# Moving the halo-row masking of z and the second bf16 part of the kernel weights from VectorE to ScalarE in the last phase

A Trainium2 kernel in raw Bass, reviewed for correctness before it was run.

## The reference

~~~python
import numpy as np
import jax
import jax.numpy as jnp
def _softmax(x, axis=-1):
    return jax.nn.softmax(x, axis=axis)
def _gelu(x):
    return jax.nn.gelu(x, approximate=True)
def _silu(x):
    return jax.nn.silu(x)
def _sigmoid(x):
    return jax.nn.sigmoid(x)
def _layernorm(x, axis=-1, eps=1e-5):
    m = jnp.mean(x, axis=axis, keepdims=True)
    v = jnp.var(x, axis=axis, keepdims=True)
    return (x - m) / jnp.sqrt(v + eps)
def _scatter_add(tgt, idx, src, axis=0):
    return tgt.at[idx].add(src)
def _segment_sum(src, seg, n):
    return jax.ops.segment_sum(src, seg, n)
kernel_name = 'mk_conv_preact_d2_conv_nchw64_c01b0d'
def setup_inputs(seed: int = 0):
    np.random.seed(seed)
    _w = jnp.asarray
    def _rec_inputs():
        import jax
        import jax.numpy as jnp
        _gk = jax.random.key(seed)
        x = -0.0003929 + 0.9999 * jax.random.normal(jax.random.fold_in(_gk, 1), (4, 64, 256, 256), jnp.float32)
        return x
    x = _rec_inputs()
    def _L0_conv_setup():
        import jax, jax.numpy as jnp
        import numpy as np
        PATCH = 8
        def _to_patches(t):
            b, c, H, W = t.shape
            t = t.reshape(b, c, H // PATCH, PATCH, W // PATCH, PATCH)
            return t.transpose(0, 1, 2, 4, 3, 5)
        def _from_patches(t):
            b, c, h, w, p1, p2 = t.shape
            return t.transpose(0, 1, 2, 4, 3, 5).reshape(b, c, h * p1, w * p2)
        key = jax.random.key(seed)
        ks = jax.random.split(key, 8)
        dim = 64
        hid = dim * 6
        x = jax.random.normal(ks[0], (4, dim, 256, 256), dtype=jnp.float32)
        w_hidden = jax.random.normal(ks[1], (hid, dim), dtype=jnp.float32) * 0.05
        b_hidden = jax.random.normal(ks[2], (hid,), dtype=jnp.float32) * 0.02
        w_dw = jax.random.normal(ks[3], (hid, 3, 3), dtype=jnp.float32) * 0.1
        b_dw = jax.random.normal(ks[4], (hid,), dtype=jnp.float32) * 0.02
        w_proj = jax.random.normal(ks[5], (dim, dim * 2), dtype=jnp.float32) * 0.05
        b_proj = jax.random.normal(ks[6], (dim,), dtype=jnp.float32) * 0.02
        ln_w = jnp.ones((dim * 2,), dtype=jnp.float32)
        ln_b = jnp.zeros((dim * 2,), dtype=jnp.float32)
        return {'x': x, 'w_hidden': w_hidden, 'b_hidden': b_hidden, 'w_dw': w_dw, 'b_dw': b_dw, 'w_proj': w_proj, 'b_proj': b_proj, 'ln_w': ln_w, 'ln_b': ln_b}
    _L0_conv_all = _L0_conv_setup()
    _L0_conv_in = {k: v for k, v in _L0_conv_all.items() if k in ('w_hidden', 'b_hidden', 'w_dw', 'b_dw', 'w_proj', 'b_proj', 'ln_w', 'ln_b', )}
    del _L0_conv_all
    def _L1_conv_setup():
        import jax, jax.numpy as jnp
        import numpy as np
        BN_EPS = 1e-05
        def _involution(x, w_reduce, b_reduce, bn_gamma, bn_beta, w_span, b_span):
            B, C, H, W = x.shape
            xp = jnp.pad(x, ((0, 0), (0, 0), (1, 1), (1, 1)))
            patches = jnp.stack([xp[:, :, i:i + H, j:j + W] for i in range(3) for j in range(3)], axis=2)
            r = jnp.einsum('oc,bchw->bohw', w_reduce, x) + b_reduce[None, :, None, None]
            mu = r.mean(axis=(0, 2, 3), keepdims=True)
            var = r.var(axis=(0, 2, 3), keepdims=True)
            rn = (r - mu) * jax.lax.rsqrt(var + BN_EPS)
            rn = jax.nn.relu(rn * bn_gamma[None, :, None, None] + bn_beta[None, :, None, None])
            kern = jnp.einsum('kc,bchw->bkhw', w_span, rn) + b_span[None, :, None, None]
            return jnp.einsum('bkhw,bckhw->bchw', kern, patches)
        key = jax.random.key(seed)
        ks = jax.random.split(key, 4)
        B, C, H, W = (8, 64, 128, 128)
        return {'x': jax.random.normal(ks[0], (B, C, H, W), jnp.float32), 'w_reduce': jax.random.normal(ks[1], (C, C), jnp.float32) * 0.05, 'b_reduce': jnp.zeros((C,), jnp.float32), 'bn_gamma': jnp.ones((C,), jnp.float32), 'bn_beta': jnp.zeros((C,), jnp.float32), 'w_span': jax.random.normal(ks[2], (9, C), jnp.float32) * 0.05, 'b_span': jnp.zeros((9,), jnp.float32), 'w_conv2': jax.random.normal(ks[3], (C, C, 3, 3), jnp.float32) * 0.02, 'b_conv2': jnp.zeros((C,), jnp.float32)}
    _L1_conv_all = _L1_conv_setup()
    _L1_conv_in = {k: v for k, v in _L1_conv_all.items() if k in ('w_reduce', 'b_reduce', 'bn_gamma', 'bn_beta', 'w_span', 'b_span', 'w_conv2', 'b_conv2', )}
    del _L1_conv_all
    return {
        "x": x,
        "L0_conv_w_hidden": _L0_conv_in["w_hidden"],
        "L0_conv_b_hidden": _L0_conv_in["b_hidden"],
        "L0_conv_w_dw": _L0_conv_in["w_dw"],
        "L0_conv_b_dw": _L0_conv_in["b_dw"],
        "L0_conv_w_proj": _L0_conv_in["w_proj"],
        "L0_conv_b_proj": _L0_conv_in["b_proj"],
        "L0_conv_ln_w": _L0_conv_in["ln_w"],
        "L0_conv_ln_b": _L0_conv_in["ln_b"],
        "L1_conv_w_reduce": _L1_conv_in["w_reduce"],
        "L1_conv_b_reduce": _L1_conv_in["b_reduce"],
        "L1_conv_bn_gamma": _L1_conv_in["bn_gamma"],
        "L1_conv_bn_beta": _L1_conv_in["bn_beta"],
        "L1_conv_w_span": _L1_conv_in["w_span"],
        "L1_conv_b_span": _L1_conv_in["b_span"],
        "L1_conv_w_conv2": _L1_conv_in["w_conv2"],
        "L1_conv_b_conv2": _L1_conv_in["b_conv2"],
    }
def reference(x, L0_conv_w_hidden, L0_conv_b_hidden, L0_conv_w_dw, L0_conv_b_dw, L0_conv_w_proj, L0_conv_b_proj, L0_conv_ln_w, L0_conv_ln_b, L1_conv_w_reduce, L1_conv_b_reduce, L1_conv_bn_gamma, L1_conv_bn_beta, L1_conv_w_span, L1_conv_b_span, L1_conv_w_conv2, L1_conv_b_conv2):
    import jax
    import jax.numpy as jnp
    def _L0_conv_ref(x, w_hidden, b_hidden, w_dw, b_dw, w_proj, b_proj, ln_w, ln_b):
        import jax, jax.numpy as jnp
        import numpy as np
        PATCH = 8
        def _to_patches(t):
            b, c, H, W = t.shape
            t = t.reshape(b, c, H // PATCH, PATCH, W // PATCH, PATCH)
            return t.transpose(0, 1, 2, 4, 3, 5)
        def _from_patches(t):
            b, c, h, w, p1, p2 = t.shape
            return t.transpose(0, 1, 2, 4, 3, 5).reshape(b, c, h * p1, w * p2)
        hidden = jnp.einsum('bchw,oc->bohw', x, w_hidden) + b_hidden[None, :, None, None]
        hid = hidden.shape[1]
        hidden = jax.lax.conv_general_dilated(hidden, w_dw[:, None, :, :], window_strides=(1, 1), padding='SAME', feature_group_count=hid, dimension_numbers=('NCHW', 'OIHW', 'NCHW')) + b_dw[None, :, None, None]
        q, k, v = jnp.split(hidden, 3, axis=1)
        q_fft = jnp.fft.rfft2(_to_patches(q))
        k_fft = jnp.fft.rfft2(_to_patches(k))
        out = jnp.fft.irfft2(q_fft * k_fft, s=(PATCH, PATCH))
        out = _from_patches(out).astype(x.dtype)
        mu = jnp.mean(out, axis=1, keepdims=True)
        var = jnp.var(out, axis=1, keepdims=True)
        out = (out - mu) / jnp.sqrt(var + 1e-05) * ln_w[None, :, None, None] + ln_b[None, :, None, None]
        output = v * out
        return jnp.einsum('bchw,oc->bohw', output, w_proj) + b_proj[None, :, None, None]
    def _L1_conv_ref(x, w_reduce, b_reduce, bn_gamma, bn_beta, w_span, b_span, w_conv2, b_conv2):
        import jax, jax.numpy as jnp
        import numpy as np
        BN_EPS = 1e-05
        def _involution(x, w_reduce, b_reduce, bn_gamma, bn_beta, w_span, b_span):
            B, C, H, W = x.shape
            xp = jnp.pad(x, ((0, 0), (0, 0), (1, 1), (1, 1)))
            patches = jnp.stack([xp[:, :, i:i + H, j:j + W] for i in range(3) for j in range(3)], axis=2)
            r = jnp.einsum('oc,bchw->bohw', w_reduce, x) + b_reduce[None, :, None, None]
            mu = r.mean(axis=(0, 2, 3), keepdims=True)
            var = r.var(axis=(0, 2, 3), keepdims=True)
            rn = (r - mu) * jax.lax.rsqrt(var + BN_EPS)
            rn = jax.nn.relu(rn * bn_gamma[None, :, None, None] + bn_beta[None, :, None, None])
            kern = jnp.einsum('kc,bchw->bkhw', w_span, rn) + b_span[None, :, None, None]
            return jnp.einsum('bkhw,bckhw->bchw', kern, patches)
        z = jax.nn.softplus(_involution(x, w_reduce, b_reduce, bn_gamma, bn_beta, w_span, b_span))
        y = jax.lax.conv_general_dilated(z, w_conv2, window_strides=(1, 1), padding=((1, 1), (1, 1)))
        y = y + b_conv2[None, :, None, None]
        return jax.nn.softplus(y)
    def _gn(v, G=32, eps=1e-5):
        B_, C_, H_, W_ = v.shape
        g = v.reshape(B_, G, C_ // G, H_, W_)
        m = jnp.mean(g, axis=(2, 3, 4), keepdims=True)
        s = jnp.var(g, axis=(2, 3, 4), keepdims=True)
        return ((g - m) / jnp.sqrt(s + eps)).reshape(v.shape)
    def _ln_c(v, eps=1e-6):
        m = jnp.mean(v, axis=1, keepdims=True)
        s = jnp.var(v, axis=1, keepdims=True)
        return (v - m) / jnp.sqrt(s + eps)
    def _ln_t(v, eps=1e-5):
        m = jnp.mean(v, axis=-1, keepdims=True)
        s = jnp.var(v, axis=-1, keepdims=True)
        return (v - m) / jnp.sqrt(s + eps)
    def _to_tokens(v):
        B_, C_, H_, W_ = v.shape
        return v.reshape(B_, C_, H_ * W_).transpose(0, 2, 1)
    def _from_tokens(t, like):
        B_, C_, H_, W_ = like.shape
        return t.transpose(0, 2, 1).reshape(B_, C_, H_, W_)
    x = x + _L0_conv_ref(_gn(x), L0_conv_w_hidden, L0_conv_b_hidden, L0_conv_w_dw, L0_conv_b_dw, L0_conv_w_proj, L0_conv_b_proj, L0_conv_ln_w, L0_conv_ln_b)
    x = x + _L1_conv_ref(_gn(x), L1_conv_w_reduce, L1_conv_b_reduce, L1_conv_bn_gamma, L1_conv_bn_beta, L1_conv_w_span, L1_conv_b_span, L1_conv_w_conv2, L1_conv_b_conv2)
    return x
_drawn_inputs = setup_inputs
def setup_inputs(seed=0):
    import zlib
    import numpy as np
    out = dict(_drawn_inputs(seed))
    spreads = {'L0_conv_ln_w': (1.0, 0.6),
     'L0_conv_ln_b': (0.0, 0.8),
     'L1_conv_b_reduce': (0.0, 0.8),
     'L1_conv_bn_gamma': (1.0, 0.6),
     'L1_conv_bn_beta': (0.0, 0.8),
     'L1_conv_b_span': (0.0, 0.479),
     'L1_conv_b_conv2': (0.0, 0.1)}
    factors = {'L0_conv_b_hidden': 8.0, 'L0_conv_b_proj': 3.08}
    for name, (base, spread) in spreads.items():
        noise = np.random.default_rng([zlib.crc32(name.encode()), seed]).standard_normal(out[name].shape)
        drawn = base * np.exp(spread * noise) if base else spread * noise
        out[name] = jnp.asarray(drawn.astype(out[name].dtype))
    for name, factor in factors.items():
        out[name] = (out[name] * factor).astype(out[name].dtype)
    return out
~~~

## The kernel before

This version passed the check below.

Parts that the change does not touch are left out, as marked.

~~~python
from contextlib import ExitStack
import numpy as np
import concourse.bass as bass
from concourse import mybir
ALU = mybir.AluOpType
ACT = mybir.ActivationFunctionType
AX_X = mybir.AxisListType.X
F32 = mybir.dt.float32
F16 = mybir.dt.float16
BF16 = mybir.dt.bfloat16
EXP_AND_LN = 6
RMAX = bass.bass_isa.ReduceOp.max
P = 128
C = 64
W = 256
WP = W + 2
PATCH = 8
R = 8
HID = 6 * C
KQ = 256
XTRA = 9
GN_EPS = 1e-5
LN_EPS = 1e-5
BN_EPS = 1e-5
WSCALE = 256.0
GCOL = 64
ORDER = [0, 2, 1, 3]
TAPS = [(dr, dc) for dr in (-1, 0, 1) for dc in (-1, 0, 1)]
def strips_of_layer1(strips):
    return (strips + 1 + 3) // 4 * 4
def build_program(nc, A, NI, S):
    NS = NI * S
    ROWS = NS * R
    NG = NS * 4
    NB = NS // 2
    N1 = strips_of_layer1(NS)
    Y1R = R * (N1 + 1) + 10
    y1 = nc.dram_tensor("y1_scratch", (C, Y1R, W), F32, kind="Internal").ap()
    y1_by_parity = y1.rearrange("c (r two) w -> c two r w", two=2)
    out_by_parity = A["out"].rearrange("c (r two) w -> c two r w", two=2)
    with ExitStack() as ctx:
        def sb(name, shape, dt=F32):
            return ctx.enter_context(nc.sbuf_tensor(name, shape, dt))
        def sem(name):
            return ctx.enter_context(nc.semaphore(name))
        bank_pair = [ctx.enter_context(nc.psum_tensor(f"banks{i}", [P, 2, 512], F32)) for i in range(4)]
# ... lines 47 to 65 left out
        with ExitStack() as ph:
            def tsb(name, shape, dt=F32):
                return ph.enter_context(nc.sbuf_tensor(name, shape, dt))
# ... lines 69 to 79 left out
            loaded = ph.enter_context(nc.semaphore("weights_loaded"))
            step = ph.enter_context(nc.semaphore("weight_step"))
            maxed = ph.enter_context(nc.semaphore("weight_max"))
            zeroed = ph.enter_context(nc.semaphore("zeros_made"))
            stored = ph.enter_context(nc.semaphore("zeros_stored"))
# ... lines 85 to 107 left out
            def _(v):
# ... lines 109 to 126 left out
                then(v.reciprocal(wmax[:, 0:1], inv_wscale[:]))
                then(v.tensor_scalar(w_all[:], w_all[:], wmax[:, 0:1], None, ALU.mult))
                then(v.tensor_copy(w_hi[:], w_all[:]))
                then(v.tensor_tensor(w_dw[:], w_all[:], w_hi[:], ALU.subtract))
                then(v.memset(w_lo_one[:], 0.0))
                then(v.tensor_copy(w_lo_pair[0:C], w_dw[0:C, 0:3, :]))
                then(v.tensor_copy(w_lo_pair[C:P], w_dw[C:P, 3:6, :]))
                then(v.tensor_copy(w_lo_one[0:C], w_dw[0:C, 6:8, :]))
                then(v.tensor_copy(w_lo_one[C:P, 0, :], w_dw[C:P, 8, :]))
                then(v.tensor_scalar(btap[:], btap[:], wmax[:, 0:1], None, ALU.mult))
                then(v.tensor_copy(b_hi[:], btap[:]))
                then(v.tensor_tensor(btap[:], btap[:], b_hi[:], ALU.subtract))
                then(v.tensor_scalar(btap[:], btap[:], b_sel[:, 1:2], None, ALU.mult))
                then(v.scalar_tensor_tensor(btap[:], b_hi[:], b_sel[:, 0:1], btap[:], ALU.mult, ALU.add))
                then(v.tensor_copy(w_lo_one[C:P, 1, :], btap[C:P]))
        def group_norm_params(blk_sems, v, layer, mv, tmp):
# ... lines 143 to 147 left out
            mean, var = mv[:, :, 0], mv[:, :, 1]
            then(v.tensor_tensor(tmp[:, 0, :], mean, mean, ALU.mult))
            then(v.tensor_tensor(tmp[:, 1, :], tmp[:, 0, :], var, ALU.add))
            then(v.tensor_copy(tmp[:, 0, :], mean))
            v.tensor_copy(tmp[:, 2, :], mean).then_inc(asked, 1)
            v.wait_ge(answered, 1)
            then(v.tensor_copy(tmp[:, 0:2, :], bank[0][:, 0:2 * NI].rearrange("p (a i) -> p a i", i=NI)))
            then(v.tensor_tensor(tmp[:, 2, :], tmp[:, 0, :], tmp[:, 0, :], ALU.mult))
            then(v.tensor_tensor(tmp[:, 2, :], tmp[:, 1, :], tmp[:, 2, :], ALU.subtract))
            v.tensor_scalar(tmp[:, 2, :], tmp[:, 2, :], 0.0, GN_EPS, ALU.max, ALU.add).then_inc(asked, 1)
            v.wait_ge(answered, 2)
            then(v.reciprocal(gn_scale[:, layer, :], tmp[:, 2, :]))
            then(v.scalar_tensor_tensor(gn_bias[:, layer, :], tmp[:, 0, :], -1.0, gn_scale[:, layer, :],
                                        ALU.mult, ALU.mult))
            return then
        def group_norm_root(act, asked, answered, tmp):
            act.wait_ge(asked, 2)
            act.activation(tmp[:, 2, :], tmp[:, 2, :], ACT.Sqrt).then_inc(answered, 1)
        with ExitStack() as ph:
            CH = 2 * R
            NC = ROWS // (2 * CH)
            PER = NC // NI
            NST = CH * W // 512
            xc = ph.enter_context(nc.sbuf_tensor("xc", [P, 2, CH * W], F32))
            st = ph.enter_context(nc.sbuf_tensor("st", [P, NC, NST * 6], F32))
            mv = ph.enter_context(nc.sbuf_tensor("mv", [P, NI, 2], F32))
            tmp = ph.enter_context(nc.sbuf_tensor("tmp", [P, 3, NI], F32))
            loaded = [ph.enter_context(nc.semaphore(f"chunk_loaded{i}")) for i in range(2)]
            used = ph.enter_context(nc.semaphore("chunk_used"))
            step = ph.enter_context(nc.semaphore("gn0_step"))
            asked = ph.enter_context(nc.semaphore("gn0_asked"))
            answered = ph.enter_context(nc.semaphore("gn0_answered"))
# ... lines 180 to 225 left out
        with ExitStack() as ph:
            def tsb(name, shape, dt=F32):
                return ph.enter_context(nc.sbuf_tensor(name, shape, dt))
            def tsem(name):
                return ph.enter_context(nc.semaphore(name))
            SL = R + 3
            SLP = R + 4
# ... lines 233 to 240 left out
            hi_side = [tsb(f"hi_side{b}", [P, WP, R], F16) for b in range(2)]
            par = [tsb(f"par{b}", [P, 6]) for b in range(2)]
            ind = tsb("ind", [P, W, R], F16)
            qk = tsb("qk", [P, 4, KQ])
# ... lines 245 to 294 left out
            b_qk, b_v, b_q, b_k, b_o, b_var, b_y = (bank[0], bank[1]), bank[2], bank[3], bank[4], bank[5], bank[6], bank[7]
            def run(eng, body, tail=None):
                body(0, True)
                if NB > 1:
# ... lines 299 to 341 left out
            def _(pool):
# ... lines 343 to 346 left out
                def less_mean(i, k):
                    pool.wait_ge(means_ready, i * 8 + k)
                    u4 = u[:].rearrange("p (t c) -> p t c", t=4)
                    nc.gpsimd.tensor_tensor(u4, u4, u_mean[:].unsqueeze(2).to_broadcast([P, 4, P]), ALU.subtract)\
                        .then_inc(u_ready, 1)
                def times_v(i, k, ring_used):
                    pool.wait_ge(affine_ready, i * 8 + (k - 1))
                    if ring_used:
                        pool.wait_ge(fin_done, i * 4 + (k - 6) // 2 + 1)
                    nc.gpsimd.tensor_tensor(w_v[(k - 2) % 4][:], t_n[:], v_s[(k - 2) % 4][:], ALU.mult).then_inc(w_ready, 1)
                def body(i, first):
                    for k in range(8):
# ... lines 359 to 368 left out
            def _(pe):
                def conv(b, out, o0, o1, tile=None, group=None):
                    n = 0
                    def one(src, dc, w):
                        nonlocal n
                        c0, cols = (16 * tile, 16) if tile is not None else (GCOL * group, GCOL)
                        px = src[:, c0 + dc + 1:c0 + dc + 1 + cols, :].rearrange("p c r -> p (c r)")
                        a, m = (px, w[:, o0:o1]) if tile is not None else (w[:, o0:o1], px)
                        r = pe.matmul(out, a, m, start=n == 0, stop=n == 13)
                        n += 1
# ... lines 379 to 439 left out
            def _(act):
                def normed(s, b):
                    act.wait_ge(x_loaded[b], (s - b) * 16 + 32)
                    act.wait_ge(par_ready, s + 1)
                    if not isinstance(s, int) or s >= 1:
                        act.wait_ge(stacks_ready, s + 0)
                        act.wait_ge(hi_made, s + 0)
                    act.activation(xn[:, :, 0:SL], xr[b][:].rearrange("p s w -> p w s"), ACT.Identity, bias=par[b][:, 1:2],
                                   scale=par[b][:, 0:1]).then_inc(xn_made, 1)
                def high_parts(s):
                    act.wait_ge(xn_masked, s + 1)
                    act.copy(hi_all[:, 1:W + 1, :], xn[:]).then_inc(hi_made, 1)
                def freq_copy(i, k, any_before):
                    act.wait_ge(k_freq, i * 8 + k)
                    if any_before:
                        act.wait_ge(u_made, i * 8 + (k - 1))
                    act.copy(k_swap[C:P, :], b_k[0:C, :])
                    act.copy(k_swap[0:C, :], b_k[C:P, :]).then_inc(k_swapped, 1)
                    act.copy(q_re[0:C, :], b_q[0:C, :])
                    act.copy(q_re[C:P, :], b_q[0:C, :]).then_inc(q_copied, 1)
                    act.wait_ge(q_copied, i * 8 + k)
                    act.copy(q_re[C:C + 4, :], b_q[C:C + 4, :])
                    act.activation(q_im[0:C, :], b_q[C:P, :], ACT.Copy, scale=imag_sign[0:C, 0:1])
                    act.activation(q_im[C:P, :], b_q[C:P, :], ACT.Copy, scale=imag_sign[C:P, 1:2]).then_inc(q_split, 1)
                def root(i, k, any_before):
                    act.wait_ge(var_done, i * 8 + (k - 1))
# ... lines 466 to 468 left out
                    act.wait_ge(log_ready, i * 8 + (k - 1))
                    act.activation(rs[:], rs[:], ACT.Exp, scale=-0.5).then_inc(rs_ready, 1)
                def affine(i, k):
                    act.wait_ge(t_ready, i * 8 + (k - 1))
                    act.activation(t_n[:], t_n[:], ACT.Identity, bias=ln_wb[:, 1:2], scale=ln_wb[:, 0:1]).then_inc(affine_ready, 1)
                def square(i, k, any_before):
                    act.wait_ge(inv_done, i * 8 + k)
# ... lines 476 to 478 left out
                def body(i, first):
                    for k in range(8):
# ... lines 481 to 486 left out
                        for h in range(2):
# ... lines 488 to 490 left out
                            act.activation(qk[:, 2 * h:2 * h + 2, :], b_qk[h][:].rearrange("p (t c) -> p t c", t=2),
                                           ACT.Copy, scale=inv_wscale[:, 0:1]).then_inc(qk_copied, 1)
                            if h == 0 and not (first and k < 2):
                                affine(i, k)
                        act.wait_ge(v_conv, i * 8 + (k + 1))
                        if not (first and k < 4):
                            act.wait_ge(w_ready, i * 8 + (k - 3))
                        act.activation(v_s[k % 4][:], b_v[:], ACT.Copy,
                                       scale=inv_wscale[:, 0:1]).then_inc(v_copied, 1)
                        if not (first and k == 0):
                            square(i, k, not (first and k == 1))
# ... lines 502 to 517 left out
            def _(v):
                def params(s, b):
                    if not isinstance(s, int) or s >= 2:
                        v.wait_ge(xn_masked, s - 1)
                    v.tensor_copy(par[b][:], tab0[:, bass.ds(s, 1), :].rearrange("p a k -> p (a k)")).then_inc(par_ready, 1)
                def masks(s, b):
                    v.wait_ge(xn_made, s + 1)
                    v.wait_ge(par_ready, s + 1)
                    for p0, top, bottom in ((0, 1, SL - 1), (C, 0, SL - 2)):
                        for slot, col in ((top, 2), (bottom, 3)):
                            last = v.tensor_scalar(xn[p0:p0 + C, :, slot], xn[p0:p0 + C, :, slot],
                                                   par[b][p0:p0 + C, col:col + 1], None, ALU.mult)
                    last.then_inc(xn_masked, 1)
                def high_stacks(s, b):
# ... lines 532 to 534 left out
                    for row, col in ((0, 4), (R - 1, 5)):
                        v.tensor_scalar(hi_ind[b][C:P, 1:W + 1, row], ind[C:P, :, row], par[b][C:P, col:col + 1], None, ALU.mult)
                    if isinstance(s, int) and s < 2:
                        v.tensor_copy(hi_ind[b][C:P, 1:W + 1, 1:R - 1], ind[C:P, :, 1:R - 1])
# ... lines 539 to 543 left out
                def low_parts(s, b):
                    v.tensor_copy(hl_all[0:C, 1:W + 1, 0:SL], hi_all[0:C, 1:W + 1, 0:SL])
                    v.tensor_tensor(hl_all[C:P, 1:W + 1, 1:SL], xn[C:P, :, 0:SL - 1], hi_all[C:P, 1:W + 1, 0:SL - 1],
                                    ALU.subtract).then_inc(low_made, 1)
                def both_stacks(s, b):
                    v.wait_ge(low_made, s + 1)
# ... lines 550 to 552 left out
                def products(i, k, any_before):
                    v.wait_ge(k_swapped, i * 8 + k)
                    v.wait_ge(q_split, i * 8 + k)
                    if any_before:
                        v.wait_ge(inv_done, i * 8 + (k - 1))
                    v.tensor_tensor(u[:], q_re[:], b_k[:], ALU.mult).then_inc(k_read, 1)
                    v.tensor_tensor(u_im[:], q_im[:], k_swap[:], ALU.mult).then_inc(u_made, 1)
                    v.wait_ge(k_read, i * 8 + k)
                    v.wait_ge(u_made, i * 8 + k)
# ... lines 562 to 564 left out
                    v.wait_ge(u_summed, i * 8 + k)
                    v.tensor_scalar(u_mean[:], u_mean[:], 1.0 / P, None, ALU.mult).then_inc(means_ready, 1)
                def over_std(i, k, any_before):
                    v.wait_ge(rs_ready, i * 8 + (k - 1))
                    if any_before:
                        v.wait_ge(w_ready, i * 8 + (k - 2))
                    v.tensor_tensor(t_n[:], b_o[:], rs[:], ALU.mult).then_inc(t_ready, 1)
                def finish(i, k):
                    m = ((k - 3) % 4) // 2
# ... lines 574 to 590 left out
                def body(i, first):
                    for k in range(8):
# ... lines 593 to 604 left out
                        if k % 4 == 1:
                            masks(s, b)
                        if k % 4 == 2:
                            high_stacks(s, b)
# ... lines 609 to 615 left out
                params(0, 0)
                masks(0, 0)
                high_stacks(0, 0)
                low_parts(0, 0)
# ... lines 620 to 623 left out
        with ExitStack() as ph:
            def tsb(name, shape, dt=F32):
                return ph.enter_context(nc.sbuf_tensor(name, shape, dt))
            def tsem(name):
                return ph.enter_context(nc.semaphore(name))
# ... lines 629 to 647 left out
            NQ = NS // 4
# ... lines 649 to 700 left out
            def _(v):
                PERI = 2 * NS // NI
# ... lines 703 to 709 left out
                for i in range(NI):
                    last = v.tensor_scalar(wrs[:, i, :], wr[:], gn_scale[:, 1, i:i + 1], None, ALU.mult)
                last.then_inc(scaled, 1)
                with v.Fori(0, NQ) as i:
# ... lines 714 to 724 left out
                then(v.tensor_tensor(rmv[:, :, 0], rmv[:, :, 0], const[:], ALU.add))
                then(v.tensor_scalar(rmv[:, :, 0], rmv[:, :, 0], vecs[:, 0:1], None, ALU.add))
                then(v.tensor_tensor(const[:], rmv[:, :, 0], rmv[:, :, 0], ALU.mult))
                then(v.tensor_tensor(rmv[:, :, 1], rmv[:, :, 1], const[:], ALU.add))
                then(v.tensor_reduce(acc[:, 0:2], rmv[:].rearrange("p i k -> p k i"), AX_X, ALU.add))
                v.tensor_copy(acc[:, 2:4], acc[:, 0:2]).then_inc(asked, 1)
                v.wait_ge(answered, 4)
                then(v.tensor_scalar(acc[:, 4:6], bank[1][:, 0:2], 1.0 / NI, None, ALU.mult))
                then(v.tensor_tensor(acc[:, 6:7], acc[:, 4:5], acc[:, 4:5], ALU.mult))
                then(v.tensor_tensor(acc[:, 7:8], acc[:, 5:6], acc[:, 6:7], ALU.subtract))
                v.tensor_scalar(acc[:, 7:8], acc[:, 7:8], 0.0, BN_EPS, ALU.max, ALU.add).then_inc(asked, 1)
                v.wait_ge(answered, 5)
                then(v.reciprocal(acc[:, 7:8], acc[:, 7:8]))
                then(v.tensor_tensor(bn_alpha[:], acc[:, 7:8], vecs[:, 1:2], ALU.mult))
                then(v.tensor_tensor(acc[:, 6:7], vecs[:, 0:1], acc[:, 4:5], ALU.subtract))
                then(v.scalar_tensor_tensor(bn_shift[:], acc[:, 6:7], bn_alpha[:, 0:1], vecs[:, 2:3], ALU.mult, ALU.add))
                for kind, src in ((0, gn_scale), (4, gn_bias)):
                    for i in range(NI):
# ... lines 743 to 750 left out
        with ExitStack() as ph:
            def tsb(name, shape, dt=F32):
                return ph.enter_context(nc.sbuf_tensor(name, shape, dt))
            def tsem(name):
                return ph.enter_context(nc.semaphore(name))
# ... lines 756 to 759 left out
            x_down = [tsb(f"x_down{b}", [P, 4, WP]) for b in range(2)]
            par = [tsb(f"par1_{b}", [P, 10]) for b in range(4)]
            rn = tsb("rn", [P, 1024])
            prod = [tsb(f"prod{k}", [P, 1024]) for k in range(9)]
# ... lines 764 to 768 left out
            res = [tsb(f"res{b}", [P, 1024]) for b in range(2)]
            kern = tsb("kern", [P, 1024])
            kern_rest = tsb("kern_rest", [P, 1024])
            kern_parts = [tsb(f"kern_parts{b}", [P, 1024], BF16) for b in range(2)]
            sel = tsb("sel", [P, 9, P], BF16)
            sel_f = tsb("sel_f", [P, 9, P])
            span_w = tsb("span_w", [P, P])
            span_b = tsb("span_b", [P, 1])
            conv_w = tsb("conv_w", [P, 6, P])
            conv_b = tsb("conv_b", [P, 1])
            w_loaded = tsem("w1_loaded")
            xa_loaded = [tsem(f"xa_loaded{b}") for b in range(2)]
            xb_loaded = [tsem(f"xb_loaded{b}") for b in range(4)]
            zeroed = tsem("zeroed1")
            par_ready = tsem("par1_ready")
            mid_normed = tsem("mid_normed")
            normed = tsem("normed")
            r_done = tsem("r_done")
            rn_ready = tsem("rn_ready")
            kern_made = tsem("kern_made")
            kern_copied = tsem("kern_copied")
            split_step = tsem("split_step")
            parts_ready = tsem("parts_ready")
            sel_ready = tsem("sel_ready")
            kern_done = tsem("kern_done")
            prod_ready = tsem("prod_ready")
            half_sum = tsem("half_sum")
            pool_step = tsem("pool_step")
            sum_step = tsem("sum_step")
            exp_step = tsem("exp_step")
            log_ready = tsem("log_ready")
            z_written = tsem("z_written")
            z_ready = tsem("z_ready")
            conv_done = [tsem(f"conv_done{h}") for h in range(2)]
            conv_copied = [tsem(f"conv_copied{h}") for h in range(2)]
            exp2_step = tsem("exp2_step")
            log2_ready = tsem("log2_ready")
            resid_added = tsem("resid_added")
            out_ready = tsem("out_ready")
            out_stored = [tsem(f"out_stored{b}") for b in range(2)]
            blk = ph.enter_context(nc.Block())
            b_kern = (bank_pair[0], bank_pair[1])
            b_r = bank_pair[2]
            b_c = bank_pair[3]
            flat = lambda t: t[:].rearrange("p a b -> p (a b)")
            NB1 = N1 // 4
            def run1(eng, body):
                body(0, True)
                if NB1 > 1:
                    with eng.Fori(1, NB1) as i:
                        body(i, False)
            @blk.sync
            def _(sp):
                def load_a(r, r1, b):
# ... lines 823 to 859 left out
            def _(pool):
                for t in x_mid + x_up + x_down + z:
                    last = nc.gpsimd.memset(t[:], 0.0)
                last.then_inc(zeroed, 1)
                for t in kern_parts:
                    last = nc.gpsimd.memset(t[:], 0.0)
                last.then_inc(zeroed, 1)
# ... lines 867 to 883 left out
            def _(pe):
# ... lines 885 to 903 left out
                def body(i, first):
                    for k in range(4):
                        pe.wait_ge(parts_ready, i * 4 + (k + 1))
                        for n in range(9):
                            if not (first and 9 * k + n < 2):
                                pe.wait_ge(prod_ready, i * 36 + (9 * k + n - 1))
                            for h in range(2):
                                last = pe.matmul(b_kern[(9 * k + n) % 2][:, h, :], sel[:, n, :],
                                                 kern_parts[k % 2][:, 512 * h:512 * h + 512], start=True, stop=True)
                            last.then_inc(kern_done, 1)
                            if n < 5 and not (first and k < 2):
# ... lines 915 to 919 left out
                        if not (first and k == 0):
                            pe.wait_ge(z_ready, i * 4 + k)
                            if not (first and k == 1):
                                pe.wait_ge(conv_copied[0], i * 4 + (k - 1))
# ... lines 924 to 933 left out
                run1(pe, body)
            @blk.scalar
            def _(act):
                def norm(u, b, src, s0, dst, col):
                    p = par[b]
                    act.activation(dst[b % 2][:, 0:3, 1:W + 1], src[:, s0:s0 + 3, :], ACT.Identity,
                                   bias=p[:, 4:5], scale=p[:, 0:1])
                    return act.activation(dst[b % 2][:, 3, 1:W + 1], src[:, s0 + 3, :], ACT.Identity,
                                          bias=p[:, 4 + col:5 + col], scale=p[:, col:col + 1])
                def norm_mid(u, b, before):
                    act.wait_ge(xa_loaded[b % 2], (u - b % 2) * 16 + 32)
                    act.wait_ge(par_ready, u + 1)
                    if before:
                        act.wait_ge(prod_ready, (u - 1) * 9)
                        act.wait_ge(r_done, (u - 1) * 2)
                    norm(u, b, xa[b % 2], 0, x_mid, 1).then_inc(mid_normed, 1)
                def norm_up(u, b):
                    act.wait_ge(xb_loaded[b], (u - b) * 8 + 32)
                    norm(u, b, xb[b], 0, x_up, 2)
                def norm_down(u, b):
                    norm(u, b, xb[b], 1, x_down, 3).then_inc(normed, 1)
                def bn_relu(u, before):
                    act.wait_ge(r_done, u * 2 + 2)
                    if before:
                        act.wait_ge(kern_made, u * 2)
                    act.activation(rn[:], flat(b_r), ACT.Relu, bias=bn_shift[:, 0:1],
                                   scale=bn_alpha[:, 0:1]).then_inc(rn_ready, 1)
                def weights_copy(u, b, before):
                    act.wait_ge(kern_made, u * 2 + 2)
                    if before:
                        act.wait_ge(split_step, u * 2)
                    if not isinstance(u, int) or u >= 2:
                        act.wait_ge(kern_done, (u - 1) * 9)
                    act.activation(kern[:], flat(b_r), ACT.Identity, bias=span_b[:, 0:1])
                    act.activation(kern_parts[b][:], flat(b_r), ACT.Identity, bias=span_b[:, 0:1]).then_inc(kern_copied, 1)
                def conv_copy(i, k, h):
                    act.wait_ge(conv_done[h], i * 4 + (k - 1))
                    part = slice(512 * h, 512 * h + 512)
                    act.activation(ab2[:, part], b_c[:, h, :], ACT.Abs, bias=conv_b[:, 0:1]).then_inc(exp2_step, 1)
                    act.activation(pre[:, part], b_c[:, h, :], ACT.Relu, bias=conv_b[:, 0:1]).then_inc(conv_copied[h], 1)
                def body(i, first):
                    for k in range(4):
                        if not (first and k == 0):
                            act.wait_ge(sum_step, i * 12 + 3 * k)
                            if not (first and k == 1):
                                act.wait_ge(z_written, i * 8 + (2 * k - 3))
                            act.activation(ab[:], inv[:], ACT.Abs).then_inc(exp_step, 1)
                            act.wait_ge(exp_step, i * 8 + (2 * k - 1))
                            act.activation(ab[:], ab[:], ACT.Exp, scale=-1.0).then_inc(exp_step, 1)
                            act.wait_ge(exp_step, i * 8 + 2 * k)
                            act.activation(ab[:], ab[:], ACT.Ln, bias=1.0).then_inc(log_ready, 1)
                        u1, b1 = i * 4 + (k + 1), (k + 1) % 4
                        norm_mid(u1, b1, not (first and k == 0))
                        norm_up(u1, b1)
                        bn_relu(u1, True)
                        norm_down(u1, b1)
                        if not (first and k < 2):
                            if not (first and k == 2):
                                act.wait_ge(out_ready, i * 4 + (k - 2))
                            conv_copy(i, k, 0)
                        weights_copy(u1, (k + 1) % 2, True)
                        if not (first and k < 2):
                            conv_copy(i, k, 1)
                        if not (first and k < 2):
                            act.wait_ge(exp2_step, i * 12 + (3 * (k - 1) - 1))
                            act.activation(ab2[:], ab2[:], ACT.Exp, scale=-1.0).then_inc(exp2_step, 1)
                            act.wait_ge(exp2_step, i * 12 + 3 * (k - 1))
                            act.activation(ab2[:], ab2[:], ACT.Ln, bias=1.0).then_inc(log2_ready, 1)
                act.add_instruction(mybir.InstLoadActFuncSet(name=nc.get_next_instruction_name(),
                                                             act_func_set_id=EXP_AND_LN, engine=mybir.EngineType.Activation, ins=[], outs=[]))
                act.wait_ge(zeroed, 2)
                act.wait_ge(w_loaded, 80)
                norm_mid(0, 0, False)
                norm_up(0, 0)
                norm_down(0, 0)
                bn_relu(0, False)
                weights_copy(0, 0, False)
                run1(act, body)
            @blk.vector
            def _(v):
                def params(u, b):
                    if not isinstance(u, int) or u >= 4:
                        v.wait_ge(normed, u - 3)
                        v.wait_ge(z_ready, u - 3)
                    v.tensor_copy(par[b][:], tab1[:, bass.ds(u, 1), :].rearrange("p a k -> p (a k)")).then_inc(par_ready, 1)
                def z_finish(i, k, third):
                    b = (k - 1) % 2
                    v.wait_ge(log_ready, i * 4 + k)
                    if third:
                        v.wait_ge(conv_done[1], i * 4 + (k - 2))
                    if not (isinstance(i, int) and k == 1):
                        v.wait_ge(conv_done[0], i * 4 + (k - 1))
                    v.scalar_tensor_tensor(z[b][:, 1:5, 1:W + 1], inv[:].rearrange("p (r w) -> p r w", w=W), 0.0,
                                           ab[:].rearrange("p (r w) -> p r w", w=W), ALU.max, ALU.add).then_inc(z_written, 1)
                    v.wait_ge(z_written, i * 8 + 2 * k - 1)
                    masks = par[(k - 1) % 4][:, 8:10]
                    v.tensor_scalar(z[1 - b][:, 0, 1:W + 1], z[b][:, 4, 1:W + 1], masks[:, 0:1], None, ALU.mult)\
                        .then_inc(z_written, 1)
                    v.wait_ge(z_written, i * 8 + 2 * k)
                    v.tensor_scalar(z[b][:, 4, 1:W + 1], z[b][:, 4, 1:W + 1], masks[:, 1:2], None, ALU.mult).then_inc(z_ready, 1)
                def out_finish(i, k):
                    v.wait_ge(log2_ready, i * 4 + (k - 1))
                    v.wait_ge(resid_added, i * 4 + (k - 1))
                    v.tensor_tensor(res[k % 2][:], res[k % 2][:], ab2[:], ALU.add).then_inc(out_ready, 1)
                def split(u, b):
                    v.wait_ge(kern_copied, u + 1)
                    v.tensor_tensor(kern_rest[C:P], kern[C:P], kern_parts[b][C:P], ALU.subtract).then_inc(split_step, 1)
                    v.wait_ge(split_step, u * 2 + 1)
                    v.tensor_copy(kern_parts[b][C:P], kern_rest[C:P]).then_inc(split_step, 1)
                    v.wait_ge(split_step, u * 2 + 2)
                    v.tensor_tensor(kern_parts[b][96:P], kern_rest[96:P], kern_parts[b][96:P], ALU.subtract).then_inc(parts_ready, 1)
                def body(i, first):
                    for k in range(4):
                        b = k % 2
                        for n, (dr, dc) in enumerate(TAPS):
                            src = {-1: x_up, 0: x_mid, 1: x_down}[dr][b]
                            v.wait_ge(kern_done, i * 36 + (9 * k + n + 1))
                            if n == 0:
                                v.wait_ge(normed, i * 4 + (k + 1))
                            if n == 0 and not (first and k == 0):
                                v.wait_ge(sum_step, i * 12 + 3 * k)
                            if n < 6 and not (first and k == 0):
                                v.wait_ge(half_sum, i * 4 + k)
                            v.tensor_tensor(prod[n][:].rearrange("p (r w) -> p r w", w=W),
                                            flat(b_kern[(9 * k + n) % 2]).rearrange("p (r w) -> p r w", w=W),
                                            src[:, :, 1 + dc:1 + dc + W], ALU.mult).then_inc(prod_ready, 1)
                            if n == 2 and not (first and k == 0):
                                z_finish(i, k, not (first and k < 3))
                            if n == 3:
                                params(i * 4 + (k + 2), (k + 2) % 4)
                        for n, (a, c) in enumerate(((prod[6], prod[7]), (inv, prod[8]), (inv, prod[0]))):
                            if n == 0:
                                v.wait_ge(prod_ready, i * 36 + (9 * k + 9))
                                if not (first and k == 0):
                                    v.wait_ge(z_written, i * 8 + 2 * k)
                            else:
                                v.wait_ge(sum_step, i * 12 + (3 * k + n))
                            if n == 2:
                                split(i * 4 + (k + 1), (k + 1) % 2)
                                v.wait_ge(half_sum, i * 4 + (k + 1))
                            v.tensor_tensor(inv[:], a[:], c[:], ALU.add).then_inc(sum_step, 1)
                        if not (first and k < 2):
                            out_finish(i, k)
                v.wait_ge(zeroed, 1)
                v.wait_ge(w_loaded, 80)
                nc.vector.tensor_copy(sel[:], sel_f[:]).then_inc(sel_ready, 1)
                params(0, 0)
                params(1, 1)
                split(0, 0)
                run1(v, body)
def shape_constants(NI, S):
    NS, N1 = NI * S, strips_of_layer1(NI * S)
    out = {}
    m = np.arange(P)
    row, patch, col = m % 8, m // 64, m // 8 % 8
    real = [(0, 0), (0, 4), (4, 0), (4, 4)]
    pairs = [(u, w) for u in range(8) for w in range(8) if (u, w) not in real and (u, w) < ((-u) % 8, (-w) % 8)]
    assert len(pairs) == 30
    slots = []
    for half in range(2):
        slots += [(pt, u, w, "r") for pt in range(2) for u, w in real[2 * half:2 * half + 2]]
        slots += [(pt, u, w, "RI"[half]) for pt in range(2) for u, w in pairs]
    f_all, g_all = np.zeros((P, P)), np.zeros((P, P))
    for f, (pt, u, w, kind) in enumerate(slots):
        th = 2 * np.pi * (u * row + w * col) / 8
        wave = (-np.sin(th) if kind == "I" else np.cos(th)) * (patch == pt)
        f_all[:, f] = wave
        g_all[f] = wave * (1 if kind == "r" else 2) / 64
    out["dft"], out["idft"] = f_all, g_all
    out["imag_sign"] = np.stack([-1.0 * (m % C >= 4), 1.0 * (m % C >= 4)], axis=1)
    out["mean_w"] = np.full((P, P), 1.0 / P)
    ch = m % C
    out["pair_avg"] = (ch[:, None] // 2 == ch[None, :] // 2) / 4.0
    out["half_avg"] = (ch[:, None] == ch[None, :]) / 2.0
    tab0 = np.ones((P, NS + 2, 6))
    tap = (m - C) % 9
# ... lines 1110 to 1144 left out
def kernel(**inputs):
# ... lines 1146 to 1149 left out
    NI, _, H, _ = x.shape
    S = H // R
# ... lines 1152 to 1157 left out
    taps = g["L0_conv_w_dw"].reshape(HID, 9).T
    arrays["w_dw"] = np.broadcast_to(taps[None], (P, 9, HID))
    rows = np.zeros((P, HID), x.dtype)
    b_rows, d_rows = rows.copy(), rows.copy()
    for part in range(2):
        p0 = C + 9 * part
# ... lines 1164 to 1168 left out
    arrays["w_projT"] = g["L0_conv_w_proj"].T
    arrays["b_proj"] = two(g["L0_conv_b_proj"])[:, None]
    arrays["w_reduceT"] = block_diagonal(g["L1_conv_w_reduce"].T)
    arrays["bn_vecs"] = two(np.stack([g["L1_conv_b_reduce"], g["L1_conv_bn_gamma"], g["L1_conv_bn_beta"]], axis=1))
# ... lines 1173 to 1190 left out
    arrays["conv_w"] = cw
    arrays["conv_b"] = two(g["L1_conv_b_conv2"])[:, None]
    arrays = {n: np.ascontiguousarray(a) for n, a in arrays.items()}
    nc = _bacc.Bacc("TRN2", target_bir_lowering=False, num_devices=1)
    A, feeds = {}, {}
    for name, a in arrays.items():
        feeds[f"in_{name}_dram"] = a
        A[name] = nc.dram_tensor(f"in_{name}_dram", a.shape, mybir.dt.from_np(a.dtype), kind="ExternalInput").ap()
    A["out"] = nc.dram_tensor("out_0_dram", (C, R * N1, W), F32, kind="ExternalOutput").ap()
# ... lines 1200 to 1204 left out
~~~

## The change

The involution and convolution phase is meant to relieve VectorE of three small per-strip operations. The carried row and the masked last row of `z` move to ScalarE as `edge_rows`, using `ACT.Copy` with a per-partition mask as scale. The bf16 copy of the weight remainder becomes `second_parts`, and the old `split` is cut into `rest` and `third_parts` around it. `split_step` gives way to `rest_made` and `second_made`, `row_copied` is added, and `z_written` now counts once per strip.

~~~diff
--- before.py
+++ after.py
@@ -786,9 +786,10 @@
             r_done = tsem("r_done")
             rn_ready = tsem("rn_ready")
             kern_made = tsem("kern_made")
             kern_copied = tsem("kern_copied")
-            split_step = tsem("split_step")
+            rest_made = tsem("rest_made")
+            second_made = tsem("second_made")
             parts_ready = tsem("parts_ready")
             sel_ready = tsem("sel_ready")
             kern_done = tsem("kern_done")
             prod_ready = tsem("prod_ready")
@@ -797,8 +798,9 @@
             sum_step = tsem("sum_step")
             exp_step = tsem("exp_step")
             log_ready = tsem("log_ready")
             z_written = tsem("z_written")
+            row_copied = tsem("row_copied")
             z_ready = tsem("z_ready")
             conv_done = [tsem(f"conv_done{h}") for h in range(2)]
             conv_copied = [tsem(f"conv_copied{h}") for h in range(2)]
             exp2_step = tsem("exp2_step")
@@ -951,8 +953,17 @@
                     act.wait_ge(xb_loaded[b], (u - b) * 8 + 32)
                     norm(u, b, xb[b], 0, x_up, 2)
                 def norm_down(u, b):
                     norm(u, b, xb[b], 1, x_down, 3).then_inc(normed, 1)
+                def edge_rows(i, k):
+                    b, masks = (k - 1) % 2, par[(k - 1) % 4][:, 8:10]
+                    act.wait_ge(z_written, i * 4 + k)
+                    act.activation(z[1 - b][:, 0, 1:W + 1], z[b][:, 4, 1:W + 1], ACT.Copy, scale=masks[:, 0:1]).then_inc(row_copied, 1)
+                    act.wait_ge(row_copied, i * 4 + k)
+                    act.activation(z[b][:, 4, 1:W + 1], z[b][:, 4, 1:W + 1], ACT.Copy, scale=masks[:, 1:2]).then_inc(z_ready, 1)
+                def second_parts(u, b):
+                    act.wait_ge(rest_made, u + 1)
+                    act.copy(kern_parts[b][C:P], kern_rest[C:P]).then_inc(second_made, 1)
                 def bn_relu(u, before):
                     act.wait_ge(r_done, u * 2 + 2)
                     if before:
                         act.wait_ge(kern_made, u * 2)
@@ -960,9 +971,9 @@
                                    scale=bn_alpha[:, 0:1]).then_inc(rn_ready, 1)
                 def weights_copy(u, b, before):
                     act.wait_ge(kern_made, u * 2 + 2)
                     if before:
-                        act.wait_ge(split_step, u * 2)
+                        act.wait_ge(rest_made, u + 0)
                     if not isinstance(u, int) or u >= 2:
                         act.wait_ge(kern_done, (u - 1) * 9)
                     act.activation(kern[:], flat(b_r), ACT.Identity, bias=span_b[:, 0:1])
                     act.activation(kern_parts[b][:], flat(b_r), ACT.Identity, bias=span_b[:, 0:1]).then_inc(kern_copied, 1)
@@ -975,17 +986,19 @@
                     for k in range(4):
                         if not (first and k == 0):
                             act.wait_ge(sum_step, i * 12 + 3 * k)
                             if not (first and k == 1):
-                                act.wait_ge(z_written, i * 8 + (2 * k - 3))
+                                act.wait_ge(z_written, i * 4 + (k - 1))
                             act.activation(ab[:], inv[:], ACT.Abs).then_inc(exp_step, 1)
                             act.wait_ge(exp_step, i * 8 + (2 * k - 1))
                             act.activation(ab[:], ab[:], ACT.Exp, scale=-1.0).then_inc(exp_step, 1)
                             act.wait_ge(exp_step, i * 8 + 2 * k)
                             act.activation(ab[:], ab[:], ACT.Ln, bias=1.0).then_inc(log_ready, 1)
                         u1, b1 = i * 4 + (k + 1), (k + 1) % 4
                         norm_mid(u1, b1, not (first and k == 0))
                         norm_up(u1, b1)
+                        if not (first and k == 0):
+                            edge_rows(i, k)
                         bn_relu(u1, True)
                         norm_down(u1, b1)
                         if not (first and k < 2):
                             if not (first and k == 2):
@@ -993,8 +1006,9 @@
                             conv_copy(i, k, 0)
                         weights_copy(u1, (k + 1) % 2, True)
                         if not (first and k < 2):
                             conv_copy(i, k, 1)
+                        second_parts(u1, (k + 1) % 2)
                         if not (first and k < 2):
                             act.wait_ge(exp2_step, i * 12 + (3 * (k - 1) - 1))
                             act.activation(ab2[:], ab2[:], ACT.Exp, scale=-1.0).then_inc(exp2_step, 1)
                             act.wait_ge(exp2_step, i * 12 + 3 * (k - 1))
@@ -1007,8 +1021,9 @@
                 norm_up(0, 0)
                 norm_down(0, 0)
                 bn_relu(0, False)
                 weights_copy(0, 0, False)
+                second_parts(0, 0)
                 run1(act, body)
             @blk.vector
             def _(v):
                 def params(u, b):
@@ -1024,24 +1039,17 @@
                     if not (isinstance(i, int) and k == 1):
                         v.wait_ge(conv_done[0], i * 4 + (k - 1))
                     v.scalar_tensor_tensor(z[b][:, 1:5, 1:W + 1], inv[:].rearrange("p (r w) -> p r w", w=W), 0.0,
                                            ab[:].rearrange("p (r w) -> p r w", w=W), ALU.max, ALU.add).then_inc(z_written, 1)
-                    v.wait_ge(z_written, i * 8 + 2 * k - 1)
-                    masks = par[(k - 1) % 4][:, 8:10]
-                    v.tensor_scalar(z[1 - b][:, 0, 1:W + 1], z[b][:, 4, 1:W + 1], masks[:, 0:1], None, ALU.mult)\
-                        .then_inc(z_written, 1)
-                    v.wait_ge(z_written, i * 8 + 2 * k)
-                    v.tensor_scalar(z[b][:, 4, 1:W + 1], z[b][:, 4, 1:W + 1], masks[:, 1:2], None, ALU.mult).then_inc(z_ready, 1)
                 def out_finish(i, k):
                     v.wait_ge(log2_ready, i * 4 + (k - 1))
                     v.wait_ge(resid_added, i * 4 + (k - 1))
                     v.tensor_tensor(res[k % 2][:], res[k % 2][:], ab2[:], ALU.add).then_inc(out_ready, 1)
-                def split(u, b):
+                def rest(u, b):
                     v.wait_ge(kern_copied, u + 1)
-                    v.tensor_tensor(kern_rest[C:P], kern[C:P], kern_parts[b][C:P], ALU.subtract).then_inc(split_step, 1)
-                    v.wait_ge(split_step, u * 2 + 1)
-                    v.tensor_copy(kern_parts[b][C:P], kern_rest[C:P]).then_inc(split_step, 1)
-                    v.wait_ge(split_step, u * 2 + 2)
+                    v.tensor_tensor(kern_rest[C:P], kern[C:P], kern_parts[b][C:P], ALU.subtract).then_inc(rest_made, 1)
+                def third_parts(u, b):
+                    v.wait_ge(second_made, u + 1)
                     v.tensor_tensor(kern_parts[b][96:P], kern_rest[96:P], kern_parts[b][96:P], ALU.subtract).then_inc(parts_ready, 1)
                 def body(i, first):
                     for k in range(4):
                         b = k % 2
@@ -1064,13 +1072,15 @@
                         for n, (a, c) in enumerate(((prod[6], prod[7]), (inv, prod[8]), (inv, prod[0]))):
                             if n == 0:
                                 v.wait_ge(prod_ready, i * 36 + (9 * k + 9))
                                 if not (first and k == 0):
-                                    v.wait_ge(z_written, i * 8 + 2 * k)
+                                    v.wait_ge(z_written, i * 4 + k)
                             else:
                                 v.wait_ge(sum_step, i * 12 + (3 * k + n))
+                            if n == 1:
+                                rest(i * 4 + (k + 1), (k + 1) % 2)
                             if n == 2:
-                                split(i * 4 + (k + 1), (k + 1) % 2)
+                                third_parts(i * 4 + (k + 1), (k + 1) % 2)
                                 v.wait_ge(half_sum, i * 4 + (k + 1))
                             v.tensor_tensor(inv[:], a[:], c[:], ALU.add).then_inc(sum_step, 1)
                         if not (first and k < 2):
                             out_finish(i, k)
@@ -1078,9 +1088,10 @@
                 v.wait_ge(w_loaded, 80)
                 nc.vector.tensor_copy(sel[:], sel_f[:]).then_inc(sel_ready, 1)
                 params(0, 0)
                 params(1, 1)
-                split(0, 0)
+                rest(0, 0)
+                third_parts(0, 0)
                 run1(v, body)
 def shape_constants(NI, S):
     NS, N1 = NI * S, strips_of_layer1(NI * S)
     out = {}
~~~

## The check

The check is the build for the chip, then a run in the instruction-level simulator with its race detector on. The run must end, and the outputs must be finite and agree with the reference within bounds. The ways it can end:

A. it passes
B. a data race: two accesses to the same memory (SBUF, PSUM or DRAM) that nothing orders, a PSUM bank conflict among them
C. a semaphore race: a wait that different increments can meet, or an increment or clear that is not ordered with a wait and can change what the wait sees
D. deadlock or hang: instructions wait on each other for ever, whether the build finds the cycle, the simulator stops, or the run times out
E. NaN or inf turns up in an output or on the way
F. wrong values: finite, but they differ from the reference by more than the check allows
G. a read of memory that was never written or still holds another tile's data, or an access out of bounds
H. the build refuses the kernel: no space, an operand or instruction that the hardware rules do not allow, or a check of the builder such as low-precision accumulation
I. the chip stops the program with an error

## The review, before the run

Write u = 4i + k for the strip step.

**Deadlock, the largest risk.** ScalarE now blocks in `edge_rows` on `z_written >= u`, ahead of `bn_relu(u1, True)`.
- VectorE raises that count at tap n=2 of step u. It needs `kern_done >= 9u+3`, `log_ready >= u`, `conv_done[0] >= u-1` and `conv_done[1] >= u-2`.
- `log_ready` is raised earlier in the same ScalarE step. The `normed >= u+1` wait is met by `norm_down` in step u-1.
- `conv_done[0] >= u-1` comes from the PE tail of step u-1. That tail waits for `z_ready >= u-1` and `conv_copied[0] >= u-2`, both from ScalarE step u-1.
- A cycle would need PE to wait for `rn_ready` of strip u+1 at or before tap 2. Part of the PE body is not shown.
- The reduce product must precede the `conv_copied[0]` wait, or the old version would already have hung. It needs `mid_normed`, raised before `edge_rows`. The span product most plausibly sits at the tail.

At the end of the step, ScalarE runs `weights_copy`, `conv_copy(…,1)`, `second_parts`, exp and log. VectorE runs `rest`, sum, `third_parts`, sum, `out_finish`. The handshakes alternate as `kern_copied`, `rest_made`, `second_made`, then `log2_ready`, with no back edge. The prologue follows the same order with counts of 1.

**Counts.**
- `z_written`: the first `z_finish` is at u=1, so it reaches u at step u. The waits are u-1 (reuse of `ab`), u (`edge_rows`) and u (reuse of `inv`). All match.
- `row_copied` and `z_ready`: one each per `edge_rows`, so each reaches u.
- `rest_made` and `second_made`: v+1 after strip v. `weights_copy(v)` waits for v, so `rest(v-1)` has finished reading `kern`.
- Each of these semaphores has one incrementing engine.

**z buffers.** At step u, b = (u-1)%2.
- The row-0 write to `z[1-b]` must follow half 0 of conv u-1. VectorE waits for `conv_done[0]` before the op that raises `z_written`, so the order carries over to ScalarE.
- Half 1 of conv u-1 may still run, as in the old version; it does not need row 0.
- Row 4 is copied before it is masked in place, because of `act.wait_ge(row_copied, i * 4 + k)`.
- `z_finish(u+2)` overwrites row 4 only after `conv_done[1] >= u`. PE reached that through `z_ready >= u`.
- For u=1 and u=2 the skipped waits have no earlier user. `zeroed >= 2` orders the initial memset.

**par.** `params(u+2)` overwrites the slot whose masks `edge_rows(u-1)` reads. Its `v.wait_ge(z_ready, u - 3)`, in its own index, becomes u-1 here. Both mask reads precede that increment. The write before the read is covered by `norm_mid`'s `par_ready` wait.

**kern_rest and kern_parts.**
- `rest(v)` overwrites `kern_rest` after VectorE has passed `second_made >= v` in `third_parts(v-1)`.
- `second_parts` writes after `rest` has read the same bytes.
- `third_parts` waits for `second_made`, so `parts_ready` tells PE that all three parts are complete.
- `weights_copy(v)` reuses a slot only after `kern_done >= 9(v-1)`, which covers strip v-2.

**Instructions and numerics.** `ACT.Copy` with an AP scale, and `act.copy` on 64 partitions, were already used in the first layer's phase. `weights_copy` already writes bf16 from ScalarE. The Trainium skill's "ScalarE: Activation LUTs" page says cheap functions such as copy are in every table set, so the exp-and-ln set still serves. The mask multiply and bf16 rounding keep their meaning. Neither moved operation adds a PSUM access.

**Least trust:** the `z_written` wait in `edge_rows` before `bn_relu`, because its freedom from a cycle depends partly on PE lines not shown. A hidden wait using the old `z_written` count is a smaller doubt; PE's visible waits use `z_ready` and `parts_ready`.

Chances: A 88%, B 4%, C 1%, D 4%, E 0.5%, F 1%, G 0.5%, H 1%, I 0%.

Forecast: A.

## The result

The version passed the check.

## Why

The pass agrees with the order of waits. Write u = 4i + k for the strip step.

**The new block in ScalarE.** In code order, ScalarE step u raises `log_ready`, normalises the middle and upper rows, and then enters `edge_rows`. There it waits on `act.wait_ge(z_written, i * 4 + k)`, ahead of `bn_relu(u1, True)`. VectorE raises that count in `z_finish` after tap 2, which needs, among other counts:
- `log_ready >= u`, raised earlier in the same ScalarE step;
- `normed >= u+1`, raised in ScalarE step u-1;
- `conv_done[0] >= u-1`, which rests on `z_ready` and `conv_copied[0]` from ScalarE step u-1.

One slip would close a cycle here. With `edge_rows` ahead of the Abs/Exp/Ln chain, ScalarE would wait for `z_written`, while VectorE waited for a `log_ready` that ScalarE had not reached (not run). A PE wait on `rn_ready` for strip u+1 before tap 2 would also close one. Part of the PE order is omitted, and the run shows that no such cycle stopped it.

**The handshake for the weight parts.** `weights_copy` raises `kern_copied`. `rest` then raises `rest_made`, `second_parts` raises `second_made`, and `third_parts` raises `parts_ready`. ScalarE calls `second_parts(u1, …)` after `weights_copy(u1, …)`. In the reverse order it would wait for a `rest` that itself waits for `kern_copied` (not run).

**Counts.** `z_written` now rises once per strip instead of twice, and all visible waits were rescaled. Had VectorE kept `i * 8 + 2 * k`, step 1 would have waited for 2 with only 1 ever reached. Had `weights_copy` kept `u * 2`, strip 1 would have waited for 2 while `rest_made` stood at 1. Both would hang (not run).

**The z rows.** The write of row 0 in `z[1 - b]` must follow half 0 of the previous convolution. VectorE waits for `conv_done[0]` before the operation that raises `z_written`, so ScalarE inherits that order. Row 4 is masked in place only after `act.wait_ge(row_copied, i * 4 + k)`. The next overwrite of the same row, in `z_finish` of step u+2, waits for `conv_done[1] >= u`, which follows `z_ready >= u`.

**The mask table.** `params` for strip U waits for `z_ready >= U-3`. At step u, U = u+2, so it waits for u-1. The slot it overwrites is the one `edge_rows` read at step u-1, and `z_ready` rises only after both mask reads. ScalarE raised that count one step earlier, so VectorE's wait closes no loop. This wait is not the sole guard: from step 2 on, `z_finish` at tap 2 has already waited for `conv_done[0] >= u-1`, which PE raises after its own wait for `z_ready >= u-1`.

**kern_rest.** Two engines now read it. `rest(v)` overwrites it after VectorE passed `second_made >= v` in `third_parts(v-1)`, which covers ScalarE's read.

**Numerics.** The moved operations are the same multiply by a mask and the same rounding to bf16. `third_parts` subtracts the second part as stored, so the third part is taken from the value ScalarE actually wrote.

The pass does not show which of these waits were strictly needed, for instance `row_copied` between two ScalarE operations. It also gives no timing.

## On a chip

The moved mask multiply and copy rely on the Copy function being in the active exp-and-ln table set; the Trainium skill's page "ScalarE: Activation LUTs" says copy is in every set, and that a missing function would give wrong results without a fault. Nothing shown is a chip run, so whether the move saves time there is open.

## The review in hindsight

The forecast was right. The step that decided it was following `z_written` back through `z_finish` to `log_ready`, `normed` and `conv_done`, and finding that what each needs from ScalarE is raised earlier in the same ScalarE step or in the step before. Its inference that the reduce product precedes PE's `conv_copied[0]` wait is sound: `conv_copy` comes after `bn_relu` in ScalarE's program, and `bn_relu` waits for `r_done`. The place of the span product was a guess, which the review marked with "most plausibly"; it gave least trust to the `z_written` wait because that wait depends partly on PE lines not shown.

One small gap: `z_ready` used to be raised by VectorE itself, so the wait on it in `params` could not block on another engine. It now waits for ScalarE at tap 3. The review used this wait to order the mask reads but left it out of the deadlock section. The count u-1, raised in ScalarE step u-1, closes it.

## What to carry to other kernels

When an operation moves to another engine, recheck each semaphore it used to raise: a wait that the engine once met by itself becomes a wait on another queue. Walk the receiving engine's step in code order and confirm that everything the new wait needs from that engine, directly or through other engines, is raised before it. When increments per trip change, rescale every wait on that semaphore and put the first two or three trips in as numbers. For a buffer that gains a reader on a second engine, find the wait that holds back its next writer.
